# A change to a kernel

A Trainium2 kernel in raw Bass. Each change is traced through the code before it is run; then its result is given, and at the end why.

## The inputs

The reference program's inputs, by name, type and shape:

~~~text
L0_attn_x: float32 [16, 256, 128]
L0_attn_w_in: float32 [384, 128]
L0_attn_w_out: float32 [128, 128]
L0_ffn_gate_w: float32 [8, 128]
L0_ffn_wg: float32 [8, 128, 176]
L0_ffn_wu: float32 [8, 128, 176]
L0_ffn_wd: float32 [8, 176, 128]
L0_ffn_swg: float32 [128, 352]
L0_ffn_swu: float32 [128, 352]
L0_ffn_swd: float32 [352, 128]
L1_attn_Wq: float32 [128, 128]
L1_attn_bq: float32 [128]
L1_attn_Wk: float32 [128, 128]
L1_attn_bk: float32 [128]
L1_attn_Wv: float32 [128, 128]
L1_attn_bv: float32 [128]
L1_attn_Wo: float32 [128, 128]
L1_attn_bo: float32 [128]
L1_attn_rel_bias: float32 [16, 257]
L1_ffn_wqkv: float32 [2, 128, 1536]
L1_ffn_q_scale: float32 [2, 64]
L1_ffn_k_scale: float32 [2, 64]
L1_ffn_wo: float32 [2, 512, 128]
L1_ffn_ln_g: float32 [2, 128]
L1_ffn_ln_b: float32 [2, 128]
L1_ffn_w1: float32 [2, 128, 682]
L1_ffn_b1: float32 [2, 682]
L1_ffn_w2: float32 [2, 341, 128]
L1_ffn_b2: float32 [2, 128]
~~~

## The kernel

This version passes the check below. Parts that the changes do not touch are left out, as marked.

~~~python
import numpy as np
import concourse.bass as bass
from concourse import mybir
from contextlib import ExitStack
F32 = mybir.dt.float32
F32R = mybir.dt.float32r
BF16 = mybir.dt.bfloat16
I32 = mybir.dt.int32
ALU = mybir.AluOpType
ACT = mybir.ActivationFunctionType
AX = mybir.AxisListType
P = 128
NBATCH, SEQ = 16, 256
TPB = SEQ // P
NT = NBATCH * TPB
H, D = 16, 8
WIN = 64
NE, INTER, SHARED = 8, 176, 352
ROUTED = NE * INTER
FEAT = ROUTED + SHARED
FH, FD = 8, 64
INNER = FH * FD
HID = 341
DEPTH = 2
# ... lines 25 to 35 left out
def shape_constants():
# ... lines 37 to 40 left out
    bias = slopes[None, :, None] * delta[:, None, :].astype(np.float32)
    l0_table = np.where(valid[:, :, None, :], bias[:, None], MASKED).astype(np.float32)
    half = np.arange(0, FD, 2, dtype=np.float32)
# ... lines 44 to 66 left out
def build_kernel(nc, t, out):
    ctx = ExitStack()
    with ctx:
        X = ctx.enter_context(nc.sbuf_tensor("X", [P, NT, P], F32))
        Y = ctx.enter_context(nc.sbuf_tensor("Y", [P, NT, P], F32))
        S = ctx.enter_context(nc.sbuf_tensor("S", [P, NT, P], F32))
        ident = ctx.enter_context(nc.sbuf_tensor("ident", [P, P], F32))
        ps = ctx.enter_context(nc.psum_tensor("ps", [P, 8, 512], F32))
        skew = nc.dram_tensor("skew_scratch", (H, 512), F32, kind="Internal").ap()
        stats = ctx.enter_context(nc.sbuf_tensor("ln1_stats", [P, NT, 6], F32))
        with ExitStack() as early:
# ... lines 78 to 81 left out
            experts_loaded = early.enter_context(nc.semaphore("experts_loaded"))
            front(nc, t, ps, X, Y, ident, wgu, wd, sel, experts_loaded, skew, wparts)
            window_attention(nc, "a0", t, ps, ident, Y, S)
            experts(nc, t, ps, ident, X, Y, S, wparts, (wgu, wd, sel, experts_loaded), stats)
        weights = inner_weights(nc, ctx)
        with ExitStack() as late:
            table = late.enter_context(nc.sbuf_tensor("a1_table", [P, TPB, H, SEQ], F32))
            table_loaded = late.enter_context(nc.semaphore("a1_table_loaded"))
# ... lines 90 to 97 stand in the diff
        sp.dma_start(table[:, tile], src).then_inc(loaded, 16)
def inner_weights(nc, ctx):
    sb = lambda n, s: ctx.enter_context(nc.sbuf_tensor("i_" + n, s, F32))
    NC = len(chunks(HID))
    return {
        "A": sb("A", [P, 2, NC, 512]),
        "scales": sb("scales", [P, DEPTH, 2, FD]),
        "wo": sb("wo", [P, DEPTH, 4, P]),
        "w1": sb("w1", [P, DEPTH, 2 * HID]),
        "w2": sb("w2", [P, DEPTH, NC, P]),
        "b1": sb("b1", [P, DEPTH, 2, NC]),
        "vecs": sb("vecs", [P, DEPTH, 2]),
        "qkv_loaded": ctx.enter_context(nc.semaphore("i_qkv_loaded")),
        "w_loaded": ctx.enter_context(nc.semaphore("i_w_loaded")),
# ... lines 112 to 114 left out
def load_inner_weights(sp, t, weights):
    scales, wo, w1, w2, b1, vecs = (weights[n] for n in ("scales", "wo", "w1", "w2", "b1", "vecs"))
    def load(dst, src):
        sp.dma_start(dst, src, allow_slow_non_contiguous=True).then_inc(weights["w_loaded"], 16)
    for l in range(DEPTH):
        sp.dma_start(raw_projections(weights)[:, l, :], t["L1_ffn_wqkv"][l]).then_inc(weights["qkv_loaded"], 16)
    for l in range(DEPTH):
# ... lines 122 to 128 left out
        for j in range(2):
            at = j * HID
# ... lines 131 to 149 left out
    return nc.scalar.activation(rstd, rstd, ACT.Exp, scale=-0.5)
# ... lines 151 to 158 left out
def front(nc, t, ps, X, Y, ident, wgu, wd, sel, experts_loaded, skew, wparts):
# ... lines 160 to 162 left out
    with ExitStack() as c:
        sb = lambda n, s, d=F32: c.enter_context(nc.sbuf_tensor("r_" + n, s, d))
        sem = lambda n: c.enter_context(nc.semaphore("r_" + n))
# ... lines 166 to 168 left out
        mean, var, rstd, shift, tmp = (sb(n, [P, NT]) for n in ("mean", "var", "rstd", "shift", "tmp"))
# ... lines 170 to 180 left out
        (ident_loaded, gate_loaded, rel_loaded, rel_ext, rel_out, var_done, seeded, refined, own_rows, other_rows, gate_T, gate_sb, x_T, x_sb,
         logits, shifted, exped) = map(sem, (
            "ident_loaded", "gate_loaded", "rel_loaded", "rel_ext", "rel_out", "var_done", "seeded", "refined", "own_rows", "other_rows", "gate_T",
            "gate_sb", "x_T", "x_sb", "logits", "shifted", "exped"))
        x_loaded = [sem(f"x_loaded{q}") for q in range(4)]
        block = c.enter_context(nc.Block())
        @block.sync
        def _(sp):
            xv = t["L0_attn_x"].rearrange("b (t p) e -> p (b t) e", p=P)
            for q in range(4):
                sp.dma_start(X[:, QT * q:QT * (q + 1), :], xv[:, QT * q:QT * (q + 1), :]).then_inc(x_loaded[q], 16)
            sp.dma_start(ident[:, :], t["c_ident"]).then_inc(ident_loaded, 16)
            sp.dma_start(gw[:, :], t["L0_ffn_gate_w"]).then_inc(gate_loaded, 16)
            sp.dma_start(desc[:, :], t["c_descending"]).then_inc(gate_loaded, 16)
            sp.dma_start(rel[:, :], t["L1_attn_rel_bias"]).then_inc(rel_loaded, 16)
            for j, (w, sw) in enumerate((("wg", "swg"), ("wu", "swu"))):
                sp.dma_start(wgu[:, j, 0:ROUTED].rearrange("p (e i) -> p e i", e=NE),
                             t["L0_ffn_" + w].rearrange("e h i -> h e i")).then_inc(experts_loaded, 16)
                sp.dma_start(wgu[:, j, ROUTED:FEAT], t["L0_ffn_" + sw]).then_inc(experts_loaded, 16)
            wdf = t["L0_ffn_wd"].rearrange("e i h -> (e i) h")
            sp.dma_start(wd[:, 0:NR, :], wdf.rearrange("(c p) h -> p c h", p=P)).then_inc(experts_loaded, 16)
            sp.dma_start(wd[:, NR:NR + full, :],
                         t["L0_ffn_swd"][0:full * P, :].rearrange("(c p) h -> p c h", p=P)).then_inc(experts_loaded, 16)
            sp.dma_start(wd[0:SHARED - full * P, NR + full, :], t["L0_ffn_swd"][full * P:SHARED, :]).then_inc(experts_loaded, 16)
            sp.dma_start(sel[:, :], t["c_select"]).then_inc(experts_loaded, 16)
            sp.wait_ge(rel_ext, 3)
            sp.dma_start(skew, ext[:, :]).then_inc(rel_out, 16)
            sp.wait_ge(rel_out, 16)
        @block.gpsimd
        def _(pool):
            pool.wait_ge(rel_loaded, 16)
            nc.gpsimd.tensor_copy(ext[:, 127:384], rel[:, :]).then_inc(rel_ext, 1)
            nc.gpsimd.tensor_copy(ext[:, 0:127], rel[:, 0:1].broadcast_to([H, 127])).then_inc(rel_ext, 1)
            nc.gpsimd.tensor_copy(ext[:, 384:512], rel[:, 256:257].broadcast_to([H, 128])).then_inc(rel_ext, 1)
        @block.tensor
        def _(pe):
            def transpose(i):
                pe.wait_ge(own_rows, i + 1)
                pe.wait_ge(other_rows, i + 1)
                if i >= 2:
                    pe.wait_ge(x_sb, i - 1)
                for k in range(4):
                    last = nc.tensor.transpose(ps[:, i % 2, k * P:(k + 1) * P], Y[:, 4 * i + k, :], ident[:, :])
                last.then_inc(x_T, 1)
            def multiply(i):
                pe.wait_ge(x_sb, i + 1)
                for k in range(4):
                    at = (4 * i + k) * NE
                    last = nc.tensor.matmul(ps[:, 2, at:at + NE], xT[:, i % 2, k * P:(k + 1) * P], gwT[:, :], start=True, stop=True)
                last.then_inc(logits, 1)
            pe.wait_ge(ident_loaded, 16)
            pe.wait_ge(gate_loaded, 32)
            nc.tensor.transpose(ps[:, 3, 0:NE], gw[:, :], ident[0:NE, 0:NE]).then_inc(gate_T, 1)
            pe.wait_ge(gate_sb, 1)
            for i in range(ROUNDS):
                transpose(i)
                if i:
                    multiply(i - 1)
            multiply(ROUNDS - 1)
        @block.scalar
        def _(act):
            def other_row(i):
                n = 4 * i + 3
                nc.scalar.activation(Y[:, n, :], X[:, n, :], ACT.Identity, bias=shift[:, n:n + 1], scale=rstd[:, n:n + 1]).then_inc(other_rows, 1)
            def keep_transposed(i):
                act.wait_ge(x_T, i + 1)
                if i >= 2:
                    act.wait_ge(logits, i - 1)
                nc.scalar.activation(xT[:, i % 2, :], ps[:, i % 2, :], ACT.Copy).then_inc(x_sb, 1)
            start_ln_exp(nc, act)
            act.wait_ge(gate_T, 1)
            nc.scalar.activation(gwT[:, :], ps[:, 3, 0:NE], ACT.Copy).then_inc(gate_sb, 1)
            act.wait_ge(var_done, 1)
            inverse_deviations(nc, act, rstd[:, :], var[:, :]).then_inc(seeded, 1)
            act.wait_ge(refined, 1)
            other_row(0)
            for i in range(ROUNDS):
                if i + 1 < ROUNDS:
                    other_row(i + 1)
                keep_transposed(i)
            act.wait_ge(shifted, 1)
            nc.scalar.activation(lg[:], lg[:], ACT.Exp).then_inc(exped, 1)
# ... lines 263 to 328 left out
def normalise(nc, name, X, Y, stats, loads):
    with ExitStack() as c:
        mean, var, rstd, shift, tmp = (c.enter_context(nc.sbuf_tensor(f"{name}_{n}", [P, NT], F32)) for n in (
            "mean", "var", "rstd", "shift", "tmp"))
        var_done, seeded, refined = (c.enter_context(nc.semaphore(f"{name}_{n}")) for n in ("var_done", "seeded", "refined"))
        block = c.enter_context(nc.Block())
        @block.sync
        def _(sp):
            loads(sp)
        @block.scalar
        def _(act):
            start_ln_exp(nc, act)
            act.wait_ge(var_done, 1)
            inverse_deviations(nc, act, rstd[:, :], var[:, :]).then_inc(seeded, 1)
            act.wait_ge(refined, 1)
            for n in range(0, NT, 2):
                nc.scalar.activation(Y[:, n, :], X[:, n, :], ACT.Identity, bias=shift[:, n:n + 1], scale=rstd[:, n:n + 1])
            act.drain()
        @block.vector
        def _(dve):
            variances(nc, dve, stats, mean[:, :], var[:, :], tmp[:, :]).then_inc(var_done, 1)
            dve.wait_ge(seeded, 1)
            refined_deviations(nc, dve, rstd[:, :], var[:, :], mean[:, :], tmp[:, :], shift[:, :]).then_inc(refined, 1)
            for n in range(1, NT, 2):
                nc.vector.tensor_scalar(Y[:, n, :], X[:, n, :], mean[:, n:n + 1], rstd[:, n:n + 1], ALU.subtract, ALU.mult)
            dve.drain()
def window_attention(nc, name, t, ps, ident, Y, S):
# ... lines 356 to 358 left out
    U = TPB * NU
    UNITS = NBATCH * U
    TILES = NBATCH * TPB
    PAD = WIN
    SCALE = float(1.0 / np.sqrt(np.float32(D)))
    NVT = 2
    KT = 1
    AHEAD, NBUF = (4, 6)
    QG = 4
    XX = HG // 2
    with ExitStack() as c:
        sb = lambda n, s: c.enter_context(nc.sbuf_tensor(name + '_' + n, s, F32))
        sem = lambda n: c.enter_context(nc.semaphore(name + '_' + n))
# ... lines 372 to 388 left out
        block = c.enter_context(nc.Block())
# ... lines 390 to 392 left out
        AT = {'xy': -7, 'qk': -6, 'v': 0}
        FIRST = AT['xy']
        DELAY = 4
        LAST = (NBATCH + DELAY - 1) * U + AT['xy'] + 1
# ... lines 397 to 401 left out
        def unit(n):
            T, u = (n // NU, n % NU)
            half, pair = (u % 2, u // 2)
            return (T // TPB, T % TPB, pair, half)
        def head(n, b, xx):
            _, _, pair, half = unit(n)
            return QG * (2 * half + b) + XX * pair + xx
        def after(eng, signal, count):
            if count > 0:
                eng.wait_ge(signal, count)
        @block.sync
        def _(sp):
            wi = t['L0_attn_w_in'].rearrange('(c p) e -> p c e', p=P)
            sp.dma_start(wnat[:, 0:3, :], wi).then_inc(w_loaded, 16)
            sp.dma_start(wnat[:, 3, :], t['L0_attn_w_out']).then_inc(w_loaded, 16)
            sp.dma_start(own[:, :], t['c_quad']).then_inc(b_loaded, 16)
            sp.dma_start(table[:], t['c_l0_table']).then_inc(b_loaded, 16)
            sp.wait_ge(w_loaded, NWL)
            sp.wait_ge(b_loaded, NBL)
# ... lines 421 to 451 left out
        def _(pe):
# ... lines 453 to 458 left out
            def job(n, kind, i):
# ... lines 460 to 473 left out
                else:
                    for v in range(NVT):
                        for k in range(TPB):
                            at = PAD + P * k - WIN * v
                            last = nc.tensor.matmul(ps[:, 7, (v * TPB + k) * P:(v * TPB + k + 1) * P], xT[:, par, at:at + P], wT[:, 2, :], start=True, stop=True)
                last.then_inc(aux_ps, 1)
            def score(n):
# ... lines 481 to 485 left out
                for w in range(2):
                    for b in range(4):
                        g = 32 * b
                        at = WIN * (2 * tile + w)
# ... lines 490 to 498 left out
            def sums(m, part):
# ... lines 500 to 505 left out
                for xx in range(part * XX // 2, (part + 1) * XX // 2):
                    x = XX * pair + xx
                    first, final = (x == 0, x == QG - 1)
                    for k in range(KT):
                        for w in range(2):
                            for g in range(4):
                                src = probT[:, (2 * m + g // 2) % 4]
                                at = ((g % 2 * XX + xx) * KT + k) * P
# ... lines 514 to 516 left out
                        for g in range(4):
                            src = probT[:, (2 * m + g // 2) % 4]
                            at = ((g % 2 * XX + xx) * KT + k) * P
# ... lines 520 to 531 left out
        def _(act):
# ... lines 533 to 536 left out
            def job(n, kind, i):
                act.wait_ge(aux_ps, n + 1)
                par = i % 2
                if kind == 'xy':
                    if i < NBATCH:
                        last = nc.scalar.activation(xT[:, par, PAD:PAD + SEQ], ps[:, 7, 0:SEQ], ACT.Copy)
                    if i >= DELAY:
                        at = (i - DELAY) * TPB
# ... lines 545 to 573 left out
        def _(dve):
            dve.wait_ge(b_loaded, NBL)
            dve.wait_ge(zeroed, NZERO)
            def add_bias(n, slot):
                i, tile, pair, half = unit(n)
# ... lines 579 to 609 left out
def bias_attention(nc, name, t, ps, ident, Y, S, bias=None, loads=None):
# ... lines 611 to 613 left out
    U = TPB * NU
    UNITS = NBATCH * U
    TILES = NBATCH * TPB
    PAD = 0
    SCALE = float(1.0 / np.sqrt(np.float32(D)))
    NVT = 1
    KT = TPB
    AHEAD, NBUF = (4, 6)
    QG = 4
    XX = HG // 2
    with ExitStack() as c:
        sb = lambda n, s: c.enter_context(nc.sbuf_tensor(name + '_' + n, s, F32))
        sem = lambda n: c.enter_context(nc.semaphore(name + '_' + n))
# ... lines 627 to 646 left out
        block = c.enter_context(nc.Block())
# ... lines 648 to 650 left out
        AT = {'x': -7, 'qk': -6, 'v': -3}
        FIRST = AT['x']
        LAST = UNITS + 4
# ... lines 654 to 658 left out
        def unit(n):
            T, u = (n // NU, n % NU)
            half, pair = (u % 2, u // 2)
            return (T // TPB, T % TPB, pair, half)
        def head(n, b, xx):
            _, _, pair, half = unit(n)
            return QG * (2 * half + b) + XX * pair + xx
        def after(eng, signal, count):
            if count > 0:
                eng.wait_ge(signal, count)
        @block.sync
        def _(sp):
            for j, w in enumerate(('Wq', 'Wk', 'Wv', 'Wo')):
                sp.dma_start(wnat[:, j, :], t['L1_attn_' + w]).then_inc(w_loaded, 16)
            sp.dma_start(own[:, :], t['c_quad']).then_inc(b_loaded, 16)
            for j, b in enumerate(('bq', 'bk')):
                sp.dma_start(bqk[:, j:j + 1], t['L1_attn_' + b].unsqueeze(1), allow_slow_non_contiguous=True).then_inc(b_loaded, 16)
            for j, b in enumerate(('bv', 'bo')):
                sp.dma_start(bvo[:, j, :], t['L1_attn_' + b].unsqueeze(0).broadcast_to([P, P])).then_inc(b_loaded, 16)
            sp.wait_ge(w_loaded, NWL)
            sp.wait_ge(b_loaded, NBL)
            if loads:
                loads(sp)
        @block.gpsimd
        def _(pool):
            nc.gpsimd.memset(V[:], 0.0).then_inc(zeroed, 1)
            nc.gpsimd.memset(ones[:], 0.0)
            pool.drain()
            for x in range(QG):
                nc.gpsimd.memset(ones[:, x, 0:D], 1.0).then_inc(zeroed, 1)
            pool.wait_ge(b_loaded, NBL)
            pool.wait_ge(zeroed, NZERO)
            def mask_keys(i):
                pool.wait_ge(k_sb, i + 1)
                nc.gpsimd.tensor_tensor(kM[:, i % 2, :, PAD:PAD + SEQ], kT[:, :].unsqueeze(1).broadcast_to([P, QG, SEQ]), own[:, :].unsqueeze(2).broadcast_to([P, QG, SEQ]), ALU.mult).then_inc(masked, 1)
            def shift(n):
                slot = n % NBUF
                pool.wait_ge(max_done, n + 1)
                s = prob[:, slot]
                nc.gpsimd.tensor_tensor(s, s, top[:, slot].unsqueeze(2).broadcast_to([P, HG, KW]), ALU.subtract).then_inc(shifted, 1)
            mask_keys(0)
            for n in range(UNITS):
                i, r = divmod(n + 4, U)
                if r == 0 and 1 <= i < NBATCH:
                    mask_keys(i)
                shift(n)
        @block.tensor
        def _(pe):
# ... lines 707 to 712 left out
            def job(n, kind, i, tile):
# ... lines 714 to 718 left out
                elif kind == 'qk':
                    rows = [xT[:, par, PAD:PAD + SEQ], xR[:, par, :]]
                    for j in range(2):
                        last = nc.tensor.matmul(ps[:, 7, j * SEQ:(j + 1) * SEQ], wT[:, j, :], rows[j], start=True, stop=True)
                elif kind == 'v':
                    for v in range(NVT):
                        for k in range(TPB):
                            at = PAD + P * k - WIN * v
                            rows = xR[:, par, at:at + P]
# ... lines 728 to 751 left out
            def sums(m, part):
# ... lines 753 to 758 left out
                for xx in range(part * XX // 2, (part + 1) * XX // 2):
                    x = XX * pair + xx
                    first, final = (x == 0, x == QG - 1)
                    for k in range(KT):
                        for w in range(1):
                            for g in range(4):
                                src = probT[:, (2 * m + g // 2) % 4]
                                at = ((g % 2 * XX + xx) * KT + k) * P
# ... lines 767 to 769 left out
                        for g in range(4):
                            src = probT[:, (2 * m + g // 2) % 4]
                            at = ((g % 2 * XX + xx) * KT + k) * P
# ... lines 773 to 825 left out
        def _(dve):
# ... lines 827 to 830 left out
            def add_bias(n, slot):
                i, tile, pair, half = unit(n)
# ... lines 833 to 871 left out
def experts(nc, t, ps, ident, X, Y, S, wparts, weights, stats):
    CH = chunks(FEAT)
    NC, NR = len(CH), ROUTED // P
    N = 512
# ... lines 876 to 878 left out
    with ExitStack() as c:
        sb = lambda n, s, d=F32: c.enter_context(nc.sbuf_tensor("e_" + n, s, d))
        sem = lambda n: c.enter_context(nc.semaphore("e_" + n))
# ... lines 882 to 897 left out
        block = c.enter_context(nc.Block())
# ... lines 899 to 908 left out
        def after(eng, signal, count):
            if not isinstance(count, int) or count > 0:
                eng.wait_ge(signal, count)
        @block.sync
        def _(sp):
            def stage(i):
                sp.dma_start(xs[:], Y[:, bass.ds(i * 4, 4), :]).then_inc(staged, 16)
                sp.dma_start(ws[:, :, 0:3 * NE], wparts[:, bass.ds(i * 4, 4), :]).then_inc(staged, 16)
            sp.wait_ge(cleared, 2)
            stage(0)
            with sp.Fori(1, ROUNDS) as i:
                sp.wait_ge(x_T, i)
                sp.wait_ge(w_T, i)
                stage(i)
            sp.wait_ge(staged, 32 * ROUNDS)
# ... lines 924 to 981 left out
        def _(act):
# ... lines 983 to 996 left out
            def part(i, parity):
                for s in range(NC + 1):
                    if s < NC and exists(i):
# ... lines 1000 to 1002 left out
                        nc.scalar.activation(sg[0:n, s % 2, :], ps[0:n, s % 2, :], ACT.Silu).then_inc(gate_sb, 1)
                    if s == 0 and exists(i - 1):
                        act.wait_ge(down, i * NC)
                        after(act, out_T, i - 1)
                        nc.scalar.activation(gT[:, :], ps[:, 7, :], ACT.Silu).then_inc(out_sb, 1)
# ... lines 1008 to 1024 left out
        def _(pool):
            nc.gpsimd.memset(ws[:], 0.0).then_inc(cleared, 1)
            nc.gpsimd.memset(sel16[:], 0.0).then_inc(cleared, 1)
            def part(i, parity):
                if exists(i):
                    for b in range(NC):
                        n = CH[b][1]
                        pool.wait_ge(h_hi, i * NC + b + 1)
                        nc.gpsimd.tensor_tensor(hh[0:n, b % HBUF, 1, :], h[0:n, b % HBUF, :],
                                                hh[0:n, b % HBUF, 0, :].bitcast(F32), ALU.subtract).then_inc(h_lo, 1)
            rounds(pool, part)
        @block.vector
        def _(dve):
# ... lines 1038 to 1041 left out
            def part(i, parity):
                for s in range(NC):
                    if exists(i):
# ... lines 1045 to 1049 left out
                        nc.vector.tensor_tensor(hs, ps[0:n, 2 + s % 2, :], sg[0:n, s % 2, :], ALU.mult).then_inc(h1, 1)
                        if s < NR:
                            dve.drain()
                            dve.wait_ge(route_ps, i * NR + s + 1)
                            nc.vector.tensor_tensor(hs, ps[0:n, 4 + s % 2, :], hs, ALU.mult).then_inc(h2, 1)
                    if s == 2 and exists(i - 1):
# ... lines 1056 to 1059 left out
                        nc.vector.tensor_tensor(X[:, bass.ds(i * 4 - 4, 4), :], X[:, bass.ds(i * 4 - 4, 4), :], upd[:],
                                                ALU.add).then_inc(x_new, 1)
# ... lines 1062 to 1070 left out
            dve.wait_ge(w_hi, 2)
            nc.vector.tensor_tensor(wd_lo[:, 0:NC - 1, :], wd[:, 0:NC - 1, :], wd_hi[:, 0:NC - 1, :].bitcast(F32),
                                    ALU.subtract).then_inc(w_lo, 1)
            rest = CH[-1][1]
# ... lines 1075 to 1081 stand in the diff
    TT = DEPTH * TILES
    QUADS = TT // 4
    LEAD = 5
    CH = chunks(HID)
    NC = len(CH)
# ... lines 1087 to 1090 left out
    QBUF = 5
    KBUF = 3
    RING = 8
    with ExitStack() as c:
        sb = lambda n, s: c.enter_context(nc.sbuf_tensor("i_" + n, s, F32))
        sem = lambda n: c.enter_context(nc.semaphore("i_" + n))
# ... lines 1097 to 1104 left out
        qk = sb("qk", [P, QBUF, 2, FH, FD])
# ... lines 1106 to 1117 left out
        ms = sb("ms", [P, 4, P])
        st = sb("st", [P, 4, 6])
        mv = sb("mv", [P, 4, 2])
        var = sb("var", [P, 4])
        rstd = sb("rstd", [P, 4])
        mtmp = sb("mtmp", [P, 4])
        mT = sb("mT", [P, N])
        G = sb("G", [P, NC, N])
        A, scales, wo, w1, w2, b1, vecs, qkv_loaded, w_loaded = (weights[n] for n in (
            "A", "scales", "wo", "w1", "w2", "b1", "vecs", "qkv_loaded", "w_loaded"))
        mn = G[:, 0, :].rearrange("p (k e) -> p k e", k=4)
        rotary = prob[:].rearrange("p b h k -> p (b h k)")[:, 0:TPB * 4 * FD].rearrange("p (t j d) -> p t j d", t=TPB, j=4)
        wqkv = raw_projections(weights)
        (once, hi_done, lo_done, ones_set, zeroed, tables, x_T, x_sb, qk_ps, sq_sb, qk_sb, sin_done, ss_done, clipped, rn_seed, rn_done,
         cos_done, rotated, qk_done, v_ps, v_sb, qk_T, qkT_sb, scores, masked, max_done, exped,
         p_T, pT_sb, pv, o_sb, o_T, oT_sb, y_ps, y_att, m_staged, m_var, m_seed, m_norm, m_T, m_sb, ga_ps, g_sb,
         a_sb, gelu_sb, hm_done, z_ps, y_mlp) = map(sem, (
            "once", "hi_done", "lo_done", "ones_set", "zeroed", "tables", "x_T", "x_sb", "qk_ps", "sq_sb", "qk_sb", "sin_done", "ss_done",
            "clipped", "rn_seed", "rn_done", "cos_done", "rotated", "qk_done", "v_ps", "v_sb",
# ... lines 1137 to 1146 stand in the diff
        def layer(T):
            return T // TILES
        def is_tile(T):
            return 0 <= T < TT
        def round_at(step, ahead):
            R, c = divmod(step - ahead, 4)
            return (R, c) if 0 <= R < QUADS else (None, c)
        def after(eng, signal, count):
            if count > 0:
                eng.wait_ge(signal, count)
        def y_tile(T):
            return T % TILES
        def projections_taken(eng, step):
            after(eng, sin_done, max(0, min(step + LEAD + 1, TT)))
        def banks_01_free(eng, step):
            projections_taken(eng, step - 1)
            R, c = round_at(step - 1, 8)
            if R is not None and c < NC:
                eng.wait_ge(g_sb, R * NC + c + 1)
                eng.wait_ge(a_sb, R * NC + c + 1)
        def bank_3_free(eng, step):
# ... lines 1168 to 1170 left out
            if R is not None and c < 2:
                eng.wait_ge(y_mlp, 2 * R + c + 1)
        @block.sync
        def _(sp):
# ... lines 1175 to 1185 left out
            def stage(R):
                sp.wait_ge(y_att, 4 * R + 4)
                after(sp, m_norm, R)
                at = y_tile(4 * R)
                sp.dma_start(ms[:, :, 0:HALF], Y[:, at:at + 4, 0:HALF]).then_inc(m_staged, 16)
                sp.dma_start(ms[1:P, :, HALF:P], Y[0:P - 1, at:at + 4, HALF:P]).then_inc(m_staged, 16)
                for k in range(2):
                    sp.dma_start(ms[0:1, 2 * k + 1, HALF:P], Y[P - 1:P, at + 2 * k, HALF:P]).then_inc(m_staged, 16)
            for step in range(FIRST, LAST):
                R, c = round_at(step, 5)
                if R is not None and c == 0:
# ... lines 1197 to 1202 stand in the diff
                    sp.wait_ge(v_next[slot // TPB], 16 * TT // VBUF)
            sp.wait_ge(m_staged, 64 * QUADS)
            sp.wait_ge(w_loaded, 16 * NLOAD)
            sp.wait_ge(once, 32)
            sp.wait_ge(qkv_loaded, 16 * DEPTH)
        @block.gpsimd
        def _(pool):
# ... lines 1210 to 1216 left out
            nc.gpsimd.memset(ms[:], 0.0).then_inc(zeroed, 1)
            def ones_row():
                pool.wait_ge(lo_done, DEPTH)
                nc.gpsimd.memset(A[:, :, 2, :], 1.0).then_inc(ones_set, 1)
            def rotate(T):
                s = qk[:, T % QBUF]
                cosines = rot[:, layer(T), T % TPB, 0::2, :].unsqueeze(2).broadcast_to([P, 2, FH, FD])
                pool.wait_ge(tables, layer(T) + 1)
                pool.wait_ge(qk_sb, T + 1)
                after(pool, qk_T, T - QBUF + 1)
                nc.gpsimd.tensor_tensor(s, raw[:, T % 2], cosines, ALU.mult).then_inc(cos_done, 1)
                pool.wait_ge(sin_done, T + 1)
                pool.drain()
                nc.gpsimd.tensor_tensor(s, s, rt[:], ALU.add).then_inc(rotated, 1)
# ... lines 1231 to 1233 left out
            def normalise(T):
# ... lines 1235 to 1237 left out
                nc.gpsimd.tensor_tensor(flat, flat, rn[:, T // TPB % 2, T % TPB].unsqueeze(2).broadcast_to([P, 2 * FH, FD]),
                                        ALU.mult).then_inc(qk_done, 1)
            def gate(R):
                pool.wait_ge(gelu_sb, R + 1)
                pool.wait_ge(a_sb, (R + 1) * NC)
                w = CH[2][1]
                nc.gpsimd.tensor_tensor(A[:, R % 2, 0:2], A[:, R % 2, 0:2], G[:, 0:2], ALU.mult)
                nc.gpsimd.tensor_tensor(A[0:w, R % 2, 2], A[0:w, R % 2, 2], G[0:w, 2], ALU.mult).then_inc(hm_done, 1)
            for step in range(FIRST, LAST):
                if is_tile(step + 2):
                    normalise(step + 2)
                e, odd = divmod(step + LEAD - 1, TPB)
                if odd and is_tile(step + LEAD - 1):
                    clip(e)
                R, c = round_at(step, 11)
                if R is not None and c == 0:
                    gate(R)
                if is_tile(step + LEAD):
# ... lines 1256 to 1261 stand in the diff
            def tokens(T):
                if T >= TILES:
                    pe.wait_ge(y_mlp, (T - TILES) // 2 + 1)
                nc.tensor.transpose(ps[:, 3, P:2 * P], Y[:, y_tile(T), :], ident[:, :]).then_inc(x_T, 1)
            def here(half, T):
                return half[:, P * (T % RING):P * (T % RING + 1)]
            def project_qk(T):
                l = layer(T)
# ... lines 1270 to 1284 left out
            def transpose_qk(T):
# ... lines 1286 to 1292 left out
                last.then_inc(qk_T, 1)
# ... lines 1294 to 1333 left out
            def transpose_out(T):
                pe.wait_ge(o_sb, T + 1)
                flat = o[:].rearrange("p h d -> p (h d)")
                for u in range(4):
                    last = nc.tensor.transpose(ps[:, 6, u * P:(u + 1) * P], flat[:, u * P:(u + 1) * P], ident[:, :])
                last.then_inc(o_T, 1)
            def project_out(T):
                pe.wait_ge(oT_sb, T + 1)
                for u in range(4):
                    last = nc.tensor.matmul(ps[:, 3, 0:P], oT[:, u, :], wo[:, layer(T), u, :], start=(u == 0), stop=(u == 3))
# ... lines 1344 to 1366 stand in the diff
                if is_tile(step):
                    after(pe, v_sb, step + 1)
                    bank_3_free(pe, step)
                    score(step)
                if is_tile(step + LEAD):
                    banks_01_free(pe, step)
                    project_qk(step + LEAD)
# ... lines 1374 to 1392 left out
                if R is not None and c == 0:
# ... lines 1394 to 1396 left out
                    mlp_tokens(R)
# ... lines 1398 to 1401 left out
                R, c = round_at(step, 8)
                if R is not None and c < NC:
                    projections_taken(pe, step)
# ... lines 1405 to 1410 stand in the diff
                act.add_instruction(mybir.InstLoadActFuncSet(act_func_set_id=LN_EXP_SET, name=nc.get_next_instruction_name(),
                                                             ins=[], outs=[]))
            load_ln_exp()
            act.wait_ge(qkv_loaded, 16 * DEPTH)
            for l in range(DEPTH):
# ... lines 1416 to 1440 left out
            def keep_qkT(T):
                k = T % KBUF
                act.wait_ge(zeroed, KZERO)
                act.wait_ge(qk_T, T + 1)
# ... lines 1445 to 1461 left out
            def inverse_deviation(R):
                act.wait_ge(m_var, R + 1)
                nc.scalar.activation(rstd[:], var[:], ACT.Ln)
                act.drain()
                nc.scalar.activation(rstd[:], rstd[:], ACT.Exp, scale=-0.5).then_inc(m_seed, 1)
            def keep_gate(R, c):
                w = CH[c][1]
# ... lines 1469 to 1480 stand in the diff
                    gelu(R)
                if is_tile(step + LEAD):
                    keep_qk(step + LEAD)
# ... lines 1484 to 1494 left out
                if is_tile(step + LEAD):
                    squares(step + LEAD)
                e, odd = divmod(step + LEAD - 1, TPB)
                if odd and is_tile(step + LEAD - 1):
                    inverse_norm(e)
                if is_tile(step + 2):
                    keep_qkT(step + 2)
# ... lines 1502 to 1507 stand in the diff
                dve.wait_ge(qkv_loaded, 16 * DEPTH)
                dve.wait_ge(hi_done, l + 1)
                nc.vector.tensor_tensor(w_lo[:, l, :], wqkv[:, l, :], w_hi[:, l, :].bitcast(F32), ALU.subtract).then_inc(lo_done, 1)
# ... lines 1511 to 1521 left out
            def refine(r, v, tmp, done):
# ... lines 1523 to 1526 left out
                nc.vector.scalar_tensor_tensor(r, tmp, 1.5, r, ALU.add, ALU.mult).then_inc(done, 1)
            def add_mask(T):
# ... lines 1529 to 1531 left out
                nc.vector.tensor_tensor(prob[:, T % 2], ps[:, 2:4, :].rearrange("p b (a k) -> p (b a) k", k=KW), mb,
                                        ALU.add).then_inc(masked, 1)
                dve.drain()
                nc.vector.tensor_reduce(top[:, T % 2], prob[:, T % 2], AX.X, ALU.max, negate=True).then_inc(max_done, 1)
# ... lines 1536 to 1544 left out
            def square_sums(T):
# ... lines 1546 to 1548 left out
                nc.vector.tensor_reduce(ss[:, e % 2, k], sq[:].rearrange("p j h d -> p (j h) d"), AX.X, ALU.add).then_inc(ss_done, 1)
# ... lines 1550 to 1552 left out
            def quotient(T):
# ... lines 1554 to 1558 left out
                nc.vector.tensor_tensor(o[:].rearrange("p (b h) d -> p b h d", b=2), sums[:, :, :, 0:FD],
                                        rden[:].unsqueeze(3).broadcast_to([P, 2, 4, FD]), ALU.mult).then_inc(o_sb, 1)
# ... lines 1561 to 1572 left out
            def bank_3_written(step):
                R, c = round_at(step, 12)
                if is_tile(step + LEAD + 1):
                    dve.wait_ge(x_T, step + LEAD + 2)
# ... lines 1577 to 1580 left out
            def add_out(T):
                dve.wait_ge(y_ps, T + 1)
                dst = Y[:, y_tile(T), :]
                nc.vector.tensor_tensor(dst, ps[:, 3, 0:P], dst, ALU.add).then_inc(y_att, 1)
            def moments(R):
                dve.wait_ge(m_staged, 64 * (R + 1))
                for k in range(4):
                    nc.vector.bn_stats(st[:, k, :], ms[:, k, :])
                dve.drain()
                for k in range(4):
                    nc.vector.bn_aggr(mv[:, k, :], st[:, k, :])
                dve.drain()
# ... lines 1593 to 1599 stand in the diff
                dve.drain()
# ... lines 1601 to 1607 stand in the diff
                l = layer(4 * R)
                dve.wait_ge(m_T, R + 1)
                after(dve, ga_ps, R * NC)
                nc.vector.tensor_scalar(mT[:, :], ps[:, 0, :], vecs[:, l, 0:1], vecs[:, l, 1:2], ALU.mult, ALU.add).then_inc(m_sb, 1)
            def keep_value(R, c):
                w = CH[c][1]
# ... lines 1614 to 1625 stand in the diff
                if not odd and is_tile(step + 2):
                    norms(e)
                if step == FIRST + 1:
                    rotation_table(0)
                    dve.drain()
                if step == FIRST + 4:
# ... lines 1632 to 1653 left out
                if R is not None and c == 0:
                    deviations(R)
                R, c = round_at(step, 8)
                if R is not None and c < NC:
                    keep_value(R, c)
                R, c = round_at(step, 6)
# ... lines 1660 to 1695 stand in the diff
        "L1_ffn_q_scale", "L1_ffn_k_scale", "L1_ffn_wo", "L1_ffn_ln_g", "L1_ffn_ln_b", "L1_ffn_w1", "L1_ffn_b1",
        "L1_ffn_w2", "L1_ffn_b2"]
def kernel(**inputs):
    import numpy as _np
# ... lines 1700 to 1713 left out
~~~

## The check

Each version is built for the chip and then run in the instruction-level simulator with its race detector on. The run must end, and the outputs must be finite and agree with the reference within bounds. A version can fail by a data race, a semaphore race, a deadlock, NaN or inf, wrong values, a read of memory that it has not written, or a refusal by the build. The simulator fills memory that was never written with NaN and refuses most reads of bytes that still belong to an earlier tile.

## Change 1, to the kernel above

~~~diff
--- before.py
+++ after.py
@@ -90,8 +90,7 @@
             normalise(nc, "ln1", X, Y, stats, lambda sp: load_bias_table(sp, skew, table, table_loaded))
             bias_attention(nc, "a1", t, ps, ident, Y, S, (table, table_loaded),
                            lambda sp: load_inner_weights(sp, t, weights))
-        inner_layers(nc, t, ps, ident, Y, weights)
-        finish(nc, X, Y, S, out)
+        inner_layers(nc, t, ps, ident, X, Y, S, out, weights)
 def load_bias_table(sp, skew, table, loaded):
     for tile in range(TPB):
         src = bass.AP(tensor=skew.tensor, offset=skew.offset + P * tile, ap=[[1, P], [512, H], [1, SEQ]])
@@ -1075,7 +1074,7 @@
             nc.vector.tensor_tensor(wd_lo[0:rest, NC - 1, :], wd[0:rest, NC - 1, :],
                                     wd_hi[0:rest, NC - 1, :].bitcast(F32), ALU.subtract).then_inc(w_lo, 1)
             rounds(dve, part)
-def inner_layers(nc, t, ps, ident, Y, weights):
+def inner_layers(nc, t, ps, ident, X, Y, S, out, weights):
     KW = 2 * WIN
     N = 512
     TILES = NBATCH * TPB
@@ -1137,10 +1136,17 @@
             "qk_T", "qkT_sb", "scores", "masked", "max_done", "exped", "p_T", "pT_sb", "pv", "o_sb", "o_T",
             "oT_sb", "y_ps", "y_att", "m_staged", "m_var", "m_seed", "m_norm", "m_T", "m_sb", "ga_ps", "g_sb", "a_sb",
             "gelu_sb", "hm_done", "z_ps", "y_mlp"))
+        silu_done, total, last_gelu, last_gated, last_silu, last_total, stored = map(sem, (
+            "silu_done", "total", "last_gelu", "last_gated", "last_silu", "last_total", "stored"))
+        last_mn = qk[:, 0, 0].rearrange("p h d -> p (h d)").rearrange("p (k e) -> p k e", k=4)
+        last_G = [qk[:, 1 + c, 0].rearrange("p h d -> p (h d)") for c in range(NC)]
+        CHUNK_BANKS = ((4, 5), (6, 7), (0, 1))
+        ov = out.rearrange("b (t p) e -> p (b t) e", p=P)
         v_own = [sem(f"v_own{slot}") for slot in range(VBUF)]
         v_next = [sem(f"v_next{slot}") for slot in range(VBUF // TPB)]
         block = c.enter_context(nc.Block())
-        FIRST, LAST = -(LEAD + 1), TT + 10
+        FIRST, LAST = -(LEAD + 1), TT + 3
+        FINAL, FIRST_FINAL = QUADS - 1, QUADS // 2
         NLOAD = DEPTH * (1 + 1 + 3 + 4 + 2 + 2)
         HZERO, KZERO, VZERO = 2, 3, 3 + VBUF
         NZERO = VZERO + 1
@@ -1197,6 +1203,14 @@
                     stage(R)
                 if is_tile(step + 1):
                     window_values(step + 1)
+            for q in range(FINAL - FIRST_FINAL):
+                sp.wait_ge(total, q + 1)
+                sp.dma_start(ov[:, 4 * q:4 * q + 4, :], X[:, 4 * q:4 * q + 4, :]).then_inc(stored, 16)
+            for half in range(2):
+                at = y_tile(4 * FINAL) + 2 * half
+                sp.wait_ge(last_total, half + 1)
+                sp.dma_start(ov[:, at:at + 2, :], X[:, at:at + 2, :]).then_inc(stored, 16)
+            sp.wait_ge(stored, 16 * (FINAL - FIRST_FINAL + 2))
             for slot in range(VBUF):
                 sp.wait_ge(v_own[slot], 16 * TT // VBUF)
                 if slot % TPB == 0:
@@ -1256,6 +1270,13 @@
                     rotate(step + LEAD)
                 if step == 0:
                     ones_row()
+            gate(FINAL - 1)
+            for q in range(FINAL - FIRST_FINAL):
+                rows = slice(4 * q, 4 * q + 4)
+                pool.wait_ge(silu_done, q + 1)
+                nc.gpsimd.tensor_tensor(Y[:, rows, :], Y[:, rows, :], S[:, rows, :], ALU.mult)
+                pool.drain()
+                nc.gpsimd.tensor_tensor(X[:, rows, :], X[:, rows, :], Y[:, rows, :], ALU.add).then_inc(total, 1)
         @block.tensor
         def _(pe):
             pe.wait_ge(w_loaded, 16 * NLOAD)
@@ -1344,23 +1365,31 @@
                 last.then_inc(y_ps, 1)
             def mlp_tokens(R):
                 pe.wait_ge(m_norm, R + 1)
+                rows = last_mn if R == FINAL else mn
                 for k in range(4):
-                    last = nc.tensor.transpose(ps[:, 0, k * P:(k + 1) * P], mn[:, k, :], ident[:, :])
+                    last = nc.tensor.transpose(ps[:, 0, k * P:(k + 1) * P], rows[:, k, :], ident[:, :])
                 last.then_inc(m_T, 1)
             def mlp_chunk(R, c):
                 a, w = CH[c]
+                banks = CHUNK_BANKS[c] if R == FINAL else (0, 1)
                 pe.wait_ge(m_sb, R + 1)
                 for j in range(2):
                     at = (1 - j) * HID + a
-                    last = nc.tensor.matmul(ps[0:w, j, :], w1[:, layer(4 * R), at:at + w], mT[:, :], start=True, stop=True)
+                    last = nc.tensor.matmul(ps[0:w, banks[j], :], w1[:, layer(4 * R), at:at + w], mT[:, :], start=True, stop=True)
                 last.then_inc(ga_ps, 1)
             def mlp_out(R, half):
-                pe.wait_ge(hm_done, R + 1)
+                if R == FINAL:
+                    pe.wait_ge(last_gated, NC)
+                else:
+                    pe.wait_ge(hm_done, R + 1)
+                bank = 3 - half if R >= FINAL - 1 else 3
+                if R == FINAL:
+                    pe.wait_ge(y_mlp, 2 * R + half - 1)
                 for k in range(2):
                     for c in range(NC):
                         w = CH[c][1] + (c == NC - 1)
                         at = P * (2 * half + k)
-                        last = nc.tensor.matmul(ps[:, 3, (2 + k) * P:(3 + k) * P], A[0:w, R % 2, c, at:at + P], w2[0:w, layer(4 * R), c, :],
+                        last = nc.tensor.matmul(ps[:, bank, (2 + k) * P:(3 + k) * P], A[0:w, R % 2, c, at:at + P], w2[0:w, layer(4 * R), c, :],
                                                 start=(c == 0), stop=(c == NC - 1))
                 last.then_inc(z_ps, 1)
             for step in range(FIRST, LAST):
@@ -1405,6 +1434,15 @@
                     if not is_tile(step + LEAD):
                         banks_01_free(pe, step)
                     mlp_chunk(R, c)
+            pe.wait_ge(g_sb, FINAL * NC)
+            pe.wait_ge(a_sb, FINAL * NC)
+            mlp_tokens(FINAL)
+            for c in range(NC):
+                mlp_chunk(FINAL, c)
+            pe.wait_ge(y_mlp, 2 * (FINAL - 1))
+            for R in (FINAL - 1, FINAL):
+                for half in range(2):
+                    mlp_out(R, half)
         @block.scalar
         def _(act):
             def load_ln_exp():
@@ -1469,12 +1507,13 @@
                 act.wait_ge(ga_ps, R * NC + c + 1)
                 after(act, hm_done, R)
                 nc.scalar.activation(G[0:w, c, :], ps[0:w, 0, :], ACT.Identity, bias=b1[0:w, layer(4 * R), 1, c:c + 1]).then_inc(g_sb, 1)
-            def gelu(R):
+            def gelu(R, back=True):
                 w = CH[2][1]
                 act.drain()
                 nc.scalar.activation(G[:, 0:2, :], G[:, 0:2, :], ACT.Gelu)
                 nc.scalar.activation(G[0:w, 2, :], G[0:w, 2, :], ACT.Gelu).then_inc(gelu_sb, 1)
-                load_ln_exp()
+                if back:
+                    load_ln_exp()
             for step in range(FIRST, LAST):
                 R, c = round_at(step, 11)
                 if R is not None and c == 0:
@@ -1502,6 +1541,28 @@
                 R, c = round_at(step, 8)
                 if R is not None and c < NC:
                     keep_gate(R, c)
+            inverse_deviation(FINAL)
+            gelu(FINAL - 1, False)
+            nc.scalar.preload_act_table(ACT.Silu)
+            for R in range(FIRST_FINAL, FINAL - 1):
+                at = y_tile(4 * R)
+                act.wait_ge(y_mlp, 2 * R + 2)
+                nc.scalar.activation(Y[:, at:at + 4, :], Y[:, at:at + 4, :], ACT.Silu).then_inc(silu_done, 1)
+            nc.scalar.preload_act_table(ACT.Gelu)
+            act.wait_ge(qk_T, TT)
+            for c in range(NC):
+                w = CH[c][1]
+                act.wait_ge(ga_ps, FINAL * NC + c + 1)
+                nc.scalar.activation(last_G[c][0:w], ps[0:w, CHUNK_BANKS[c][0], :], ACT.Gelu,
+                                     bias=b1[0:w, DEPTH - 1, 1, c:c + 1]).then_inc(last_gelu, 1)
+            nc.scalar.preload_act_table(ACT.Silu)
+            at = y_tile(4 * (FINAL - 1))
+            act.wait_ge(y_mlp, 2 * FINAL)
+            nc.scalar.activation(Y[:, at:at + 4, :], Y[:, at:at + 4, :], ACT.Silu).then_inc(silu_done, 1)
+            for half in range(2):
+                at = y_tile(4 * FINAL) + 2 * half
+                act.wait_ge(y_mlp, 2 * FINAL + half + 1)
+                nc.scalar.activation(Y[:, at:at + 2, :], Y[:, at:at + 2, :], ACT.Silu).then_inc(last_silu, 1)
         @block.vector
         def _(dve):
             def low_weights(l):
@@ -1593,7 +1654,11 @@
                 nc.vector.tensor_scalar(var[:], mv[:, :, 1], 1e-5, None, ALU.add).then_inc(m_var, 1)
             def deviations(R):
                 dve.wait_ge(m_seed, R + 1)
-                after(dve, hm_done, R)
+                if R == FINAL:
+                    dve.wait_ge(qk_T, TT)
+                else:
+                    after(dve, hm_done, R)
+                rows = last_mn if R == FINAL else mn
                 nc.vector.scalar_tensor_tensor(mtmp[:], var[:], -0.5, rstd[:], ALU.mult, ALU.mult)
                 dve.drain()
                 nc.vector.tensor_tensor(mtmp[:], mtmp[:], rstd[:], ALU.mult)
@@ -1601,7 +1666,7 @@
                 nc.vector.scalar_tensor_tensor(rstd[:], mtmp[:], 1.5, rstd[:], ALU.add, ALU.mult)
                 dve.drain()
                 for k in range(4):
-                    last = nc.vector.tensor_scalar(mn[:, k, :], ms[:, k, :], mv[:, k, 0:1], rstd[:, k:k + 1],
+                    last = nc.vector.tensor_scalar(rows[:, k, :], ms[:, k, :], mv[:, k, 0:1], rstd[:, k:k + 1],
                                                    ALU.subtract, ALU.mult)
                 last.then_inc(m_norm, 1)
             def keep_mlp_tokens(R):
@@ -1614,12 +1679,14 @@
                 dve.wait_ge(ones_set, 1)
                 dve.wait_ge(ga_ps, R * NC + c + 1)
                 after(dve, z_ps, 2 * (R - 1))
-                nc.vector.tensor_scalar(A[0:w, R % 2, c, :], ps[0:w, 1, :], b1[0:w, layer(4 * R), 0, c:c + 1], None,
+                bank = CHUNK_BANKS[c][1] if R == FINAL else 1
+                nc.vector.tensor_scalar(A[0:w, R % 2, c, :], ps[0:w, bank, :], b1[0:w, layer(4 * R), 0, c:c + 1], None,
                                         ALU.add).then_inc(a_sb, 1)
             def add_mlp(R, half):
                 dve.wait_ge(z_ps, 2 * R + half + 1)
                 at = y_tile(4 * R) + 2 * half
-                nc.vector.tensor_tensor(Y[:, at:at + 2, :], ps[:, 3, 2 * P:4 * P].rearrange("p (k e) -> p k e", k=2), Y[:, at:at + 2, :],
+                bank = 3 - half if R >= FINAL - 1 else 3
+                nc.vector.tensor_tensor(Y[:, at:at + 2, :], ps[:, bank, 2 * P:4 * P].rearrange("p (k e) -> p k e", k=2), Y[:, at:at + 2, :],
                                         ALU.add).then_inc(y_mlp, 1)
             for step in range(FIRST, LAST):
                 e, odd = divmod(step + 2, TPB)
@@ -1660,36 +1727,25 @@
                 if R is not None and c == 0:
                     moments(R)
                 dve.drain()
-def finish(nc, X, Y, S, out):
-    Q = NT // 4
-    ov = out.rearrange("b (t p) e -> p (b t) e", p=P)
-    with ExitStack() as c:
-        sem = lambda n: c.enter_context(nc.semaphore("f_" + n))
-        gated, product, total, stored = map(sem, ("gated", "product", "total", "stored"))
-        block = c.enter_context(nc.Block())
-        @block.scalar
-        def _(act):
-            for q in range(4):
-                nc.scalar.activation(Y[:, q * Q:(q + 1) * Q, :], Y[:, q * Q:(q + 1) * Q, :], ACT.Silu).then_inc(gated, 1)
-        @block.gpsimd
-        def _(pool):
-            for q in range(4):
-                pool.wait_ge(gated, q + 1)
-                s = slice(q * Q, (q + 1) * Q)
-                nc.gpsimd.tensor_tensor(Y[:, s, :], Y[:, s, :], S[:, s, :], ALU.mult).then_inc(product, 1)
-        @block.vector
-        def _(dve):
-            for q in range(4):
-                dve.wait_ge(product, q + 1)
-                s = slice(q * Q, (q + 1) * Q)
-                nc.vector.tensor_tensor(X[:, s, :], Y[:, s, :], X[:, s, :], ALU.add).then_inc(total, 1)
-        @block.sync
-        def _(sp):
-            for q in range(4):
-                sp.wait_ge(total, q + 1)
-                s = slice(q * Q, (q + 1) * Q)
-                sp.dma_start(ov[:, s, :], X[:, s, :]).then_inc(stored, 16)
-            sp.wait_ge(stored, 64)
+            deviations(FINAL)
+            keep_mlp_tokens(FINAL)
+            for c in range(NC):
+                keep_value(FINAL, c)
+            for half in range(2):
+                add_mlp(FINAL - 1, half)
+            dve.drain()
+            for c in range(NC):
+                w = CH[c][1]
+                dve.wait_ge(last_gelu, c + 1)
+                nc.vector.tensor_tensor(A[0:w, FINAL % 2, c, :], A[0:w, FINAL % 2, c, :], last_G[c][0:w], ALU.mult).then_inc(last_gated, 1)
+            for half in range(2):
+                add_mlp(FINAL, half)
+            for half in range(2):
+                at = y_tile(4 * FINAL) + 2 * half
+                dve.wait_ge(last_silu, half + 1)
+                nc.vector.tensor_tensor(Y[:, at:at + 2, :], Y[:, at:at + 2, :], S[:, at:at + 2, :], ALU.mult)
+                dve.drain()
+                nc.vector.tensor_tensor(X[:, at:at + 2, :], X[:, at:at + 2, :], Y[:, at:at + 2, :], ALU.add).then_inc(last_total, 1)
 _INS = ["L0_attn_x", "L0_attn_w_in", "L0_attn_w_out", "L0_ffn_gate_w", "L0_ffn_wg", "L0_ffn_wu", "L0_ffn_wd",
         "L0_ffn_swg", "L0_ffn_swu", "L0_ffn_swd", "L1_attn_Wq", "L1_attn_bq", "L1_attn_Wk", "L1_attn_bk",
         "L1_attn_Wv", "L1_attn_bv", "L1_attn_Wo", "L1_attn_bo", "L1_attn_rel_bias", "L1_ffn_wqkv",
~~~

### Trace

**Step 1. The hunks in order.**
- Top level: `finish` is no longer called, and `inner_layers` takes X, S and out.
- Setup: seven semaphores; `last_mn` aliases qk slot 0; `last_G` aliases qk slots 1 to 3; `CHUNK_BANKS`, `ov`. `LAST` goes from TT+10 to TT+3. New `FINAL`, `FIRST_FINAL`.
- SP: waits `total` and `last_total`, stores X, waits `stored`.
- Pool: `gate(FINAL - 1)`, then Y*S and X+Y for seven quads.
- PE: `mlp_tokens`, `mlp_chunk`, `mlp_out` get FINAL variants (banks 4-7, 0, 1, 2, 3) and a tail.
- ACT: `gelu` gains `back`; the tail has Silu and the fused final Gelu.
- DVE: `deviations`, `keep_value`, `add_mlp` variants and a tail.
- `finish` is deleted.

**Step 2. Constants and which rounds the shorter loop drops.** TILES = 32, TT = 64, QUADS = 16, FINAL = 15, FIRST_FINAL = 8, NC = 3 (widths 128, 128, 85). The loop runs steps -6 to 66.

`stage` uses ahead 5, so R = 15 falls at step 65, inside. `moments` uses `round_at(step, 6)`, so R = 15 falls at step 66, inside. `mlp_chunk`, `keep_gate` and `keep_value` use ahead 8: R = 14 has steps 64 to 66, inside; R = 15 would start at 68. `gate` and `gelu` use ahead 11: R = 13 at 63, R = 14 at 67, outside. DVE's `bank_3_written` uses 12, giving R = 13 at steps 64 and 65.

The tails supply `gate(14)`, `gelu(14)`, `mlp_out(14)`, `add_mlp(14)` and everything of round 15 from `inverse_deviation` on. The loop calls of `inverse_deviation`, `mlp_tokens`, `deviations` and `mlp_out` have left-out guards. `moments` comes last in a DVE step and `deviations` sits above it, so a first trip for R = 15 at step 67 is consistent, and nothing printed shows a doubled call.

**Step 3. Can the tails deadlock?** ACT first does `inverse_deviation(15)`, needing `m_var` 16 from `moments(15)`, already in DVE's loop. That raises `m_seed` to 16. DVE's `deviations(15)` needs that and `qk_T` 64, raised in PE's loop. `m_norm` becomes 16.

PE has waited `g_sb` 45 and `a_sb` 45, both finished at step 66, and runs `mlp_tokens(15)`. DVE's `keep_mlp_tokens` raises `m_sb` to 16. PE issues three chunks (`ga_ps` 46, 47, 48). DVE's `keep_value(15, c)` also needs `z_ps` 28, which is round 13 in the loop.

PE then waits `y_mlp` 28 (round 13) and `hm_done` 15. Pool's `gate(14)` needs `gelu_sb` 15, and ACT gives it right after `inverse_deviation` without depending on PE's tail. `z_ps` reaches 29 and 30, and DVE's `add_mlp(14)` raises `y_mlp` to 30.

ACT's Silu loop needs `y_mlp` 18 to 28, all loop values. The final Gelu needs `ga_ps` 46 to 48; `last_gelu` reaches 3 and `last_gated` reaches 3. PE's `mlp_out(15)` waits `y_mlp` 29 and 30, then `z_ps` reaches 31 and 32. ACT's remaining waits are 30, 31, 32. No cycle.

**Step 4. Is a PSUM bank overwritten or shared?** Chunk 0 writes banks 4 and 5, chunk 1 banks 6 and 7, after `pe.wait_ge(m_sb, R + 1)` at 16. That value follows `moments(15)`, which follows `m_staged` 1024, then `y_att` 64 on SP, then `project_out(63)` and its evacuated inputs `oT_sb`, `o_sb`, `pT_sb`. So attention's reads in those banks precede it.

Chunk 2 writes banks 0 and 1. Bank 0 holds the transposed tokens, which `keep_mlp_tokens` reads before raising `m_sb`, and bank 1's reader of round 14 is covered by `a_sb` 45. While chunks go out, ACT reads 4, 6, 0 and DVE reads 5, 7, 1: never one bank for both.

`mlp_out(14)`: half 0 in bank 3 after `y_mlp` 28, half 1 in bank 2, whose last scores were consumed before `y_att` 64. Round 15 half 0 returns to bank 3 after `y_mlp` 29, half 1 to bank 2 after 30. `add_mlp` uses the same `3 - half`. The Trainium skill's collision rule is kept, and each k group opens with `start` only after the previous one ended.

**Step 5. Are the qk aliases free?** Tiles 60 to 63 occupy slots 0 to 3. PE is their last reader, and `qk_T` 64 is raised on the last transpose of tile 63; the skill states that matmuls complete in program order. DVE waits it in `deviations(15)`, ACT before the first Gelu. Pool's rotate and normalise writes feed those transposes. Each slot's `[P, 8, 64]` half flattens to 512, matching 4 by 128 and N. `last_mn` is slot 0 and `last_G` is slots 1 to 3: disjoint. Left-out lines might alias qk, but none is printed.

**Step 6. Are G and A safe?** Round 14's G is still in use by `gelu(14)` and `gate(14)`; round 15 touches neither, since both its operands moved. A slot 1 was last read by `mlp_out(13)`, covered by `z_ps` 28. Row 85 of chunk 2 keeps its ones, since the writes stop at `0:w`. The in-place `A * last_G` reads what `keep_value` wrote on the same engine; `dve.drain()` after `add_mlp(14)` separates them. PE reads after `last_gated` 3.

**Step 7. Y, S, X, and the stores.** Round 8 + q maps to tiles 4q to 4q+3. ACT's Silu waits for both halves in `y_mlp`, by which time the stage DMAs of that quad have completed through `m_staged`. Layer 1 reads no later copy of those rows.

`silu_done` rises 6 times for rounds 8 to 13 and once for 14, making 7; Pool consumes 7 and puts a drain between Y*S and X+Y. The cores handle their own partitions in both, so no cross-core read arises.

The last quad is tiles 28 to 31, done on DVE in halves after `last_silu`, with a drain. SP stores seven quads plus two halves: 9 × 16, equal to `16 * (FINAL - FIRST_FINAL + 2)`. All 32 tiles are covered exactly once.

**Step 8. Operands and tables.** Pool's operands are SBUF only. DVE's `add_mlp` has one PSUM input. ACT's Gelu reads PSUM with a bias column from `b1` at layer 1, the same value `layer(60)` gave. `inverse_deviation(15)` still runs under the table that `gelu(13)` reloaded; after it no Ln or Exp follows, so `back=False` loses nothing. Silu and Gelu each follow their own preload. There is no SBUF growth.

**Step 9. Weighing.** No printed line yields a fault. The riskiest new access is PE's write of chunk 0 to banks 4 and 5, closed by `pe.wait_ge(m_sb, R + 1)`; next is ACT's write into qk, closed by `act.wait_ge(qk_T, TT)`. The residue is left-out loop guards and the preload call. The forecast is a pass.

Verdict before the run: it passes the check (chance of passing: 87 in 100).

### Result

The version passed the check. It also gave the right result on a Trainium2 chip.

## Why change 1 passed

A near version failed with a data race:

~~~text
RaceCondition: Single-core race (core 0)
READ(i_A) without proper synchronization with prior op WRITE(i_A) which is DVE instruction #2196, but this READ is only synchronized with DVE instructions through #2195.
Prior Instruction I-26008 : DVE TensorScalarPtr wait:S[i_z_ps]>=28 out=[dt.float32@i_A_set+1536:[[3072, 128], [1, 512]]] in=[dt.float32@ps_set+2560:[[4096, 128], [1, 512]], dt.float32@i_b1_set+6:[[12, 128], [1, 1]]] op0=AluOpType.add reverse0=False op1=AluOpType.bypass reverse1=False apply_transpose=False is_tensor_scalar_addr=False is_scalar_tensor_tensor=False is_tensor_tensor_scan=False negate_second_output=False  update:S[i_a_sb]++1
[cut]
~~~

From that version to this one:

~~~diff
--- before.py
+++ after.py
@@ -1734,4 +1734,5 @@
             for half in range(2):
                 add_mlp(FINAL - 1, half)
+            dve.drain()
             for c in range(NC):
                 w = CH[c][1]
~~~

The weakest place is inside DVE's own tail. `keep_value(FINAL, c)` writes `A[0:w, R % 2, c, :]`, and the final multiply reads those bytes on the same engine. Its only wait, `dve.wait_ge(last_gelu, c + 1)`, counts ACT's Gelu and says nothing of DVE's write. `a_sb` is raised by that write, but the printed multiply does not wait on it.

The line that orders the pair is `dve.drain()` after `add_mlp(FINAL - 1, half)`. The near version differs only by lacking it. Its message names the write: `wait:S[i_z_ps]>=28`, `i_A_set+1536` (slot 1, chunk 0), `ps_set+2560` (bank 5), `i_b1_set+6`, which together are `keep_value(15, 0)`. The message as printed is cut before the reading instruction; likely it is the multiply for chunk 0.

The rule applied is the message's: a later instruction must be synchronised with the prior write. That agrees with the Vector engine page, which states that the implicit flush does not make a same-engine read-after-write safe; the PSUM page states that an explicit drain waits for the engine to go idle. The Vector page also measured that one intervening DVE op removes the staleness, and several stand between here. Whether the near version would go wrong on a chip is not shown.

The other new places close: `CHUNK_BANKS` behind `m_sb`, the qk aliases behind `qk_T`.

The trace in hindsight. The forecast was right. Step 6 decided it: it saw that the multiply reads on DVE what `keep_value` wrote there, and closed it with the drain, the very line the near version lacks. Step 9 ranked the bank 4 and 5 write as the riskiest access and did not list this pair; that is a matter of ranking.

One sentence of step 8 is too wide: the Gelu in `gelu(FINAL - 1, False)` comes straight after `inverse_deviation(FINAL)` and before the tail's first preload, so not every Gelu follows its own preload; the passing run shows no harm from it. Recounted: steps -6 to 66, `ga_ps` 46 to 48, `z_ps` 28, seven `silu_done`, 9 stores of 16.

Step 2 inferred the steps at which `deviations` runs from the printed order, because its `round_at` call is left out, and step 5 left possible further qk aliases open. The passing run shows no race or deadlock from either in the simulator; the chip run shows a right result, not the absence of a race.

To carry over. When a tail is moved onto one engine and a later instruction reads what an earlier one on that engine wrote, look for the drain or semaphore that covers that very write; a wait on another engine's count covers it only if that count, directly or through other waits, follows that write's completion.
